# Double-buffered squared activations in the ternary FFN, with the final chunk's square sums of the last FFN moved to another engine

A Trainium2 kernel in raw Bass, reviewed for correctness before it was run.

## The reference

~~~python
import numpy as np
import jax
import jax.numpy as jnp
def _softmax(x, axis=-1):
    return jax.nn.softmax(x, axis=axis)
def _gelu(x):
    return jax.nn.gelu(x, approximate=True)
def _silu(x):
    return jax.nn.silu(x)
def _sigmoid(x):
    return jax.nn.sigmoid(x)
def _layernorm(x, axis=-1, eps=1e-05):
    m = jnp.mean(x, axis=axis, keepdims=True)
    v = jnp.var(x, axis=axis, keepdims=True)
    return (x - m) / jnp.sqrt(v + eps)
def _scatter_add(tgt, idx, src, axis=0):
    return tgt.at[idx].add(src)
def _segment_sum(src, seg, n):
    return jax.ops.segment_sum(src, seg, n)
kernel_name = 'mk_macaron_d2_jaxref_r8_ca16bf'
def setup_inputs(seed: int=0):
    np.random.seed(seed)
    _w = jnp.asarray
    def _L0_attn_setup():
        import jax, jax.numpy as jnp
        import numpy as np
        B, S, D_IN = (2, 256, 128)
        D_OUT, H, WINDOW = (128, 16, 64)
        HD = D_OUT // H
        key = jax.random.key(seed)
        k1, k2, k3, k4 = jax.random.split(key, 4)
        scale_in = 1.0 / np.sqrt(D_IN)
        scale_out = 1.0 / np.sqrt(D_OUT)
        return {'x': jax.random.normal(k1, (B, S, D_IN), dtype=jnp.float32), 'w_qkv': jax.random.normal(k2, (3 * D_OUT, D_IN), dtype=jnp.float32) * scale_in, 'w_out': jax.random.normal(k3, (D_OUT, D_OUT), dtype=jnp.float32) * scale_out, 'b_out': jax.random.normal(k4, (D_OUT,), dtype=jnp.float32) * scale_out}
    _L0_attn_in = _L0_attn_setup()
    def _L0_ffn_setup():
        import jax, jax.numpy as jnp
        import numpy as np
        B, T, D = (1, 256, 128)
        E, DFF = (8, 512)
        def _gating(logits):
            S, num_e = logits.shape
            gates = jax.nn.softmax(logits.astype(jnp.float32), axis=1)
            idx1 = jnp.argmax(gates, axis=1)
            mask1 = jax.nn.one_hot(idx1, num_e, dtype=jnp.int32)
            logits_ex1 = jnp.where(mask1.astype(bool), -jnp.inf, logits)
            idx2 = jnp.argmax(logits_ex1, axis=1)
            mask2 = jax.nn.one_hot(idx2, num_e, dtype=jnp.int32)
            loc1 = jnp.cumsum(mask1, axis=0) - 1
            loc2 = jnp.cumsum(mask2, axis=0) - 1 + jnp.sum(mask1, axis=0, keepdims=True)
            loc1_s = jnp.sum(loc1 * mask1, axis=1)
            loc2_s = jnp.sum(loc2 * mask2, axis=1)
            g1 = jnp.sum(gates * mask1, axis=1)
            g2 = jnp.sum(gates * mask2, axis=1)
            denom = jnp.maximum(g1 + g2, jnp.finfo(jnp.float32).eps)
            g1, g2 = (g1 / denom, g2 / denom)
            cap = S
            loc1_sc = jax.nn.one_hot(loc1_s, cap, dtype=jnp.float32)
            loc2_sc = jax.nn.one_hot(loc2_s, cap, dtype=jnp.float32)
            combine = (g1[:, None] * mask1)[:, :, None] * loc1_sc[:, None, :] + (g2[:, None] * mask2)[:, :, None] * loc2_sc[:, None, :]
            dispatch_mask = combine != 0
            return (combine.astype(logits.dtype), dispatch_mask)
        key = jax.random.key(seed)
        k1, k2, k3, k4 = jax.random.split(key, 4)
        x = jax.random.normal(k1, (B, T, D), dtype=jnp.float32)
        Wg = jax.random.normal(k2, (D, E), dtype=jnp.float32) * (1.0 / np.sqrt(D))
        w1 = jax.random.normal(k3, (D, DFF), dtype=jnp.float32) * (1.0 / np.sqrt(D))
        w2 = jax.random.normal(k4, (DFF, D), dtype=jnp.float32) * (1.0 / np.sqrt(DFF))
        return {'x': x, 'Wg': Wg, 'w1': w1, 'w2': w2}
    _L0_ffn_in = _L0_ffn_setup()
    def _L1_attn_setup():
        import jax, jax.numpy as jnp
        import numpy as np
        from jax import lax
        D_MODEL = 128
        D_STATE = 16
        D_CONV = 4
        EXPAND = 2
        D_INNER = EXPAND * D_MODEL
        DT_RANK = -(-D_MODEL // 16)
        B, L = (2, 128)
        def _selective_scan(u, delta, a, b, c):
            deltaA = jnp.exp(jnp.einsum('bld,dn->bldn', delta, a))
            deltaBu = jnp.einsum('bld,bln,bld->bldn', delta, b, u)
            def step(h, inp):
                dA_t, dBu_t, c_t = inp
                h = dA_t * h + dBu_t
                y = jnp.einsum('bdn,bn->bd', h, c_t)
                return (h, y)
            h0 = jnp.zeros((u.shape[0], u.shape[2], a.shape[1]), dtype=u.dtype)
            xs = (jnp.moveaxis(deltaA, 1, 0), jnp.moveaxis(deltaBu, 1, 0), jnp.moveaxis(c, 1, 0))
            _, ys = lax.scan(step, h0, xs)
            return jnp.moveaxis(ys, 0, 1)
        key = jax.random.key(seed)
        ks = jax.random.split(key, 10)
        s = 0.02
        x = jax.random.normal(ks[0], (B, L, D_MODEL), dtype=jnp.float32)
        in_proj_w = jax.random.normal(ks[1], (2 * D_INNER, D_MODEL), dtype=jnp.float32) * s
        in_proj_b = jnp.zeros((2 * D_INNER,), dtype=jnp.float32)
        conv_w = jax.random.normal(ks[2], (D_INNER, 1, D_CONV), dtype=jnp.float32) * 0.1
        conv_b = jnp.zeros((D_INNER,), dtype=jnp.float32)
        x_proj_w = jax.random.normal(ks[3], (DT_RANK + 2 * D_STATE, D_INNER), dtype=jnp.float32) * s
        dt_proj_w = jax.random.normal(ks[4], (D_INNER, DT_RANK), dtype=jnp.float32) * s
        dt_proj_b = jnp.zeros((D_INNER,), dtype=jnp.float32)
        A_log = jnp.log(jnp.broadcast_to(jnp.arange(1, D_STATE + 1, dtype=jnp.float32), (D_INNER, D_STATE)))
        D_param = jnp.ones((D_INNER,), dtype=jnp.float32)
        out_proj_w = jax.random.normal(ks[5], (D_MODEL, D_INNER), dtype=jnp.float32) * s
        out_proj_b = jnp.zeros((D_MODEL,), dtype=jnp.float32)
        return dict(x=x, in_proj_w=in_proj_w, in_proj_b=in_proj_b, conv_w=conv_w, conv_b=conv_b, x_proj_w=x_proj_w, dt_proj_w=dt_proj_w, dt_proj_b=dt_proj_b, A_log=A_log, D_param=D_param, out_proj_w=out_proj_w, out_proj_b=out_proj_b)
    _L1_attn_in = _L1_attn_setup()
    def _L1_ffn_setup():
        import jax, jax.numpy as jnp
        import numpy as np
        EPS = 1e-08
        def _ternary_linear(x, w):
            alpha = jnp.mean(jnp.abs(w))
            w_t = jnp.sign(w) * (jnp.abs(w) > 0.5 * alpha).astype(w.dtype)
            w_q = w + jax.lax.stop_gradient(w_t - w)
            d = x.shape[-1]
            rms = jnp.sqrt(jnp.sum(x * x, axis=-1, keepdims=True)) / jnp.sqrt(jnp.asarray(d, x.dtype))
            x_norm = x / (rms + EPS)
            return jnp.einsum('bsd,fd->bsf', x_norm, w_q)
        key = jax.random.key(seed)
        k1, k2, k3 = jax.random.split(key, 3)
        d_model, d_ff = (128, 512)
        B, S = (4, 512)
        x = jax.random.normal(k1, (B, S, d_model), dtype=jnp.float32)
        w_up = jax.random.normal(k2, (d_ff, d_model), dtype=jnp.float32) * 0.02
        w_down = jax.random.normal(k3, (d_model, d_ff), dtype=jnp.float32) * 0.02
        return {'x': x, 'w_up': w_up, 'w_down': w_down}
    _L1_ffn_in = _L1_ffn_setup()
    _d = {'L0_attn_x': _L0_attn_in['x'], 'L0_attn_w_qkv': _L0_attn_in['w_qkv'], 'L0_attn_w_out': _L0_attn_in['w_out'], 'L0_attn_b_out': _L0_attn_in['b_out'], 'L0_ffn_Wg': _L0_ffn_in['Wg'], 'L0_ffn_w1': _L0_ffn_in['w1'], 'L0_ffn_w2': _L0_ffn_in['w2'], 'L1_attn_in_proj_w': _L1_attn_in['in_proj_w'], 'L1_attn_in_proj_b': _L1_attn_in['in_proj_b'], 'L1_attn_conv_w': _L1_attn_in['conv_w'], 'L1_attn_conv_b': _L1_attn_in['conv_b'], 'L1_attn_x_proj_w': _L1_attn_in['x_proj_w'], 'L1_attn_dt_proj_w': _L1_attn_in['dt_proj_w'], 'L1_attn_dt_proj_b': _L1_attn_in['dt_proj_b'], 'L1_attn_A_log': _L1_attn_in['A_log'], 'L1_attn_D_param': _L1_attn_in['D_param'], 'L1_attn_out_proj_w': _L1_attn_in['out_proj_w'], 'L1_attn_out_proj_b': _L1_attn_in['out_proj_b'], 'L1_ffn_w_up': _L1_ffn_in['w_up'], 'L1_ffn_w_down': _L1_ffn_in['w_down']}
    _x0 = _d['L0_attn_x']
    _d['L0_attn_x'] = jax.random.normal(jax.random.fold_in(jax.random.key(seed), 1), (2, 1024, 128), dtype=_x0.dtype)
    del _x0
    return _d
def reference(L0_attn_x, L0_attn_w_qkv, L0_attn_w_out, L0_attn_b_out, L0_ffn_Wg, L0_ffn_w1, L0_ffn_w2, L1_attn_in_proj_w, L1_attn_in_proj_b, L1_attn_conv_w, L1_attn_conv_b, L1_attn_x_proj_w, L1_attn_dt_proj_w, L1_attn_dt_proj_b, L1_attn_A_log, L1_attn_D_param, L1_attn_out_proj_w, L1_attn_out_proj_b, L1_ffn_w_up, L1_ffn_w_down):
    def _L0_attn_ref(x, w_qkv, w_out, b_out):
        import jax, jax.numpy as jnp
        import numpy as np
        B, S, D_IN = (2, 256, 128)
        D_OUT, H, WINDOW = (128, 16, 64)
        HD = D_OUT // H
        b, s, _ = x.shape
        qkv = jnp.einsum('bsi,oi->bso', x, w_qkv)
        q, k, v = jnp.split(qkv, 3, axis=-1)
        def heads(t):
            return t.reshape(b, s, H, HD).transpose(0, 2, 1, 3)
        q, k, v = (heads(q), heads(k), heads(v))
        scores = jnp.einsum('bhqd,bhkd->bhqk', q, k) / jnp.sqrt(jnp.asarray(HD, x.dtype))
        i = jnp.arange(s)[:, None]
        j = jnp.arange(s)[None, :]
        allowed = (j <= i) & (i - j < WINDOW)
        scores = jnp.where(allowed[None, None], scores, jnp.asarray(-jnp.inf, x.dtype))
        attn = jax.nn.softmax(scores, axis=-1)
        ctx = jnp.einsum('bhqk,bhkd->bhqd', attn, v)
        ctx = ctx.transpose(0, 2, 1, 3).reshape(b, s, D_OUT)
        return jnp.einsum('bso,po->bsp', ctx, w_out) + b_out
    def _L0_ffn_ref(x, Wg, w1, w2):
        import jax, jax.numpy as jnp
        import numpy as np
        B, T, D = (1, 256, 128)
        E, DFF = (8, 512)
        def _gating(logits):
            S, num_e = logits.shape
            gates = jax.nn.softmax(logits.astype(jnp.float32), axis=1)
            idx1 = jnp.argmax(gates, axis=1)
            mask1 = jax.nn.one_hot(idx1, num_e, dtype=jnp.int32)
            logits_ex1 = jnp.where(mask1.astype(bool), -jnp.inf, logits)
            idx2 = jnp.argmax(logits_ex1, axis=1)
            mask2 = jax.nn.one_hot(idx2, num_e, dtype=jnp.int32)
            loc1 = jnp.cumsum(mask1, axis=0) - 1
            loc2 = jnp.cumsum(mask2, axis=0) - 1 + jnp.sum(mask1, axis=0, keepdims=True)
            loc1_s = jnp.sum(loc1 * mask1, axis=1)
            loc2_s = jnp.sum(loc2 * mask2, axis=1)
            g1 = jnp.sum(gates * mask1, axis=1)
            g2 = jnp.sum(gates * mask2, axis=1)
            denom = jnp.maximum(g1 + g2, jnp.finfo(jnp.float32).eps)
            g1, g2 = (g1 / denom, g2 / denom)
            cap = S
            loc1_sc = jax.nn.one_hot(loc1_s, cap, dtype=jnp.float32)
            loc2_sc = jax.nn.one_hot(loc2_s, cap, dtype=jnp.float32)
            combine = (g1[:, None] * mask1)[:, :, None] * loc1_sc[:, None, :] + (g2[:, None] * mask2)[:, :, None] * loc2_sc[:, None, :]
            dispatch_mask = combine != 0
            return (combine.astype(logits.dtype), dispatch_mask)
        d_model = x.shape[2]
        xs = x.reshape(-1, d_model)
        logits = xs @ Wg
        combine, dispatch_mask = _gating(logits)
        dispatched = jnp.einsum('sec,sm->ecm', dispatch_mask.astype(jnp.float32), xs)
        expert_out = jax.nn.relu(dispatched @ w1) @ w2
        out = jnp.einsum('sec,ecm->sm', combine, expert_out)
        return out.reshape(x.shape)
    def _L1_attn_ref(x, in_proj_w, in_proj_b, conv_w, conv_b, x_proj_w, dt_proj_w, dt_proj_b, A_log, D_param, out_proj_w, out_proj_b):
        import jax, jax.numpy as jnp
        import numpy as np
        from jax import lax
        D_MODEL = 128
        D_STATE = 16
        D_CONV = 4
        EXPAND = 2
        D_INNER = EXPAND * D_MODEL
        DT_RANK = -(-D_MODEL // 16)
        B, L = (2, 128)
        def _selective_scan(u, delta, a, b, c):
            deltaA = jnp.exp(jnp.einsum('bld,dn->bldn', delta, a))
            deltaBu = jnp.einsum('bld,bln,bld->bldn', delta, b, u)
            def step(h, inp):
                dA_t, dBu_t, c_t = inp
                h = dA_t * h + dBu_t
                y = jnp.einsum('bdn,bn->bd', h, c_t)
                return (h, y)
            h0 = jnp.zeros((u.shape[0], u.shape[2], a.shape[1]), dtype=u.dtype)
            xs = (jnp.moveaxis(deltaA, 1, 0), jnp.moveaxis(deltaBu, 1, 0), jnp.moveaxis(c, 1, 0))
            _, ys = lax.scan(step, h0, xs)
            return jnp.moveaxis(ys, 0, 1)
        x_and_res = x @ in_proj_w.T + in_proj_b
        x_b, res = jnp.split(x_and_res, [D_INNER], axis=-1)
        xc = jnp.transpose(x_b, (0, 2, 1))
        xc = lax.conv_general_dilated(xc, conv_w, window_strides=(1,), padding=[(D_CONV - 1, 0)], dimension_numbers=('NCH', 'OIH', 'NCH'), feature_group_count=D_INNER)
        xc = xc + conv_b[None, :, None]
        x_b = jax.nn.silu(jnp.transpose(xc, (0, 2, 1)))
        x_dbl = x_b @ x_proj_w.T
        delta, b, c = jnp.split(x_dbl, [DT_RANK, DT_RANK + D_STATE], axis=-1)
        delta = jax.nn.softplus(delta @ dt_proj_w.T + dt_proj_b)
        a = -jnp.exp(A_log)
        y = _selective_scan(x_b, delta, a, b, c)
        y = y + x_b * D_param
        y = y * jax.nn.silu(res)
        return y @ out_proj_w.T + out_proj_b
    def _L1_ffn_ref(x, w_up, w_down):
        import jax, jax.numpy as jnp
        import numpy as np
        EPS = 1e-08
        def _ternary_linear(x, w):
            alpha = jnp.mean(jnp.abs(w))
            w_t = jnp.sign(w) * (jnp.abs(w) > 0.5 * alpha).astype(w.dtype)
            w_q = w + jax.lax.stop_gradient(w_t - w)
            d = x.shape[-1]
            rms = jnp.sqrt(jnp.sum(x * x, axis=-1, keepdims=True)) / jnp.sqrt(jnp.asarray(d, x.dtype))
            x_norm = x / (rms + EPS)
            return jnp.einsum('bsd,fd->bsf', x_norm, w_q)
        h = jax.nn.gelu(_ternary_linear(x, w_up), approximate=False)
        return _ternary_linear(h, w_down)
    x = L0_attn_x
    x = x + 0.5 * _L0_ffn_ref(_layernorm(x, axis=-1), L0_ffn_Wg, L0_ffn_w1, L0_ffn_w2)
    x = x + _L0_attn_ref(_layernorm(x, axis=-1), L0_attn_w_qkv, L0_attn_w_out, L0_attn_b_out)
    x = x + 0.5 * _L0_ffn_ref(_layernorm(x, axis=-1), L0_ffn_Wg, L0_ffn_w1, L0_ffn_w2)
    x = x + 0.5 * _L1_ffn_ref(_layernorm(x, axis=-1), L1_ffn_w_up, L1_ffn_w_down)
    x = x + _L1_attn_ref(_layernorm(x, axis=-1), L1_attn_in_proj_w, L1_attn_in_proj_b, L1_attn_conv_w, L1_attn_conv_b, L1_attn_x_proj_w, L1_attn_dt_proj_w, L1_attn_dt_proj_b, L1_attn_A_log, L1_attn_D_param, L1_attn_out_proj_w, L1_attn_out_proj_b)
    x = x + 0.5 * _L1_ffn_ref(_layernorm(x, axis=-1), L1_ffn_w_up, L1_ffn_w_down)
    return x
_drawn_inputs = setup_inputs
def setup_inputs(seed=0):
    import zlib
    import numpy as np
    out = dict(_drawn_inputs(seed))
    spreads = {'L1_attn_in_proj_b': (0.0, 0.8),
     'L1_attn_conv_b': (0.0, 0.8),
     'L1_attn_dt_proj_b': (0.0, 0.8),
     'L1_attn_D_param': (1.0, 0.6),
     'L1_attn_out_proj_b': (0.0, 0.8)}
    factors = {'L0_ffn_Wg': 8.0,
     'L1_attn_in_proj_w': 8.0,
     'L1_attn_conv_w': 8.0,
     'L1_attn_x_proj_w': 8.0,
     'L1_attn_dt_proj_w': 8.0,
     'L1_attn_A_log': 8.0,
     'L1_attn_out_proj_w': 8.0}
    for name, (base, spread) in spreads.items():
        noise = np.random.default_rng([zlib.crc32(name.encode()), seed]).standard_normal(out[name].shape)
        drawn = base * np.exp(spread * noise) if base else spread * noise
        out[name] = jnp.asarray(drawn.astype(out[name].dtype))
    for name, factor in factors.items():
        out[name] = (out[name] * factor).astype(out[name].dtype)
    return out
~~~

## The kernel before

This version passed the check below.

Parts that the change does not touch are left out, as marked.

~~~python
from contextlib import ExitStack
import concourse.bass as bass
from concourse import mybir
F32 = mybir.dt.float32
BF16 = mybir.dt.bfloat16
ALU = mybir.AluOpType
ACT = mybir.ActivationFunctionType
AX = mybir.AxisListType
P = 128
CH = 512
TPC = CH // P
LN_EPS = 1e-5
RMS_EPS = 1e-8
F32_EPS = 1.1920928955078125e-07
MASKED = -1.0e30
def macaron_kernel(nc, x_in, w_qkvT, w_outT, b_out, Wg, w1, w2, in_wT, in_b, conv_w, conv_b,
                   xp_wT, dt_wT, dt_b, A_log, D_param, op_wT, op_b, upT, downT, out):
    B, L, D = x_in.shape
    T = B * L
    NT = T // P
    NC = T // CH
    TPB = L // P
    E = Wg.shape[1]
    DFF = w1.shape[1]
    KB = DFF // P
    H, HD, WIN = 16, 8, 64
    JG = 4
    HPG = H // JG
    DI = in_wT.shape[1] // 2
    HV = DI // P
    DC = conv_w.shape[1]
    NS = A_log.shape[1]
    RK = dt_wT.shape[0]
# ... lines 34 to 36 left out
    with ExitStack() as ctx:
        def sb(name, shape, dt=F32):
            return ctx.enter_context(nc.sbuf_tensor(name, shape, dt))
        def sem(name):
            return ctx.enter_context(nc.semaphore(name))
# ... lines 42 to 44 left out
        bo = sb("bo", [P, P])
        wg = sb("wg", [P, E])
        wmoe = sb("wmoe", [P, 2 * DFF])
        w1s, w2s = wmoe[:, 0:DFF], wmoe[:, DFF:].rearrange("p (k n) -> p k n", n=P)
        wup = sb("wup", [P, DFF])
        wdn = sb("wdn", [P, KB, P])
        bin_ = sb("bin_", [P, 2 * HV])
        cw = sb("cw", [P, HV, DC])
        cb = sb("cb", [P, HV])
        wx = sb("wx", [P, HV, KS3 + RK])
        wdt = sb("wdt", [P, DI])
        alog = sb("alog", [P, HV * NS])
        aneg = sb("aneg", [P, HV * NS])
        dpar = sb("dpar", [P, HV])
        wop = sb("wop", [P, HV, P])
        bop = sb("bop", [P, P])
        ident = sb("ident", [P, P])
        identb = sb("identb", [P, P], BF16)
        ones = sb("ones", [P, P])
        qmask = sb("qmask", [P, HPG])
        sel = sb("sel", [KS3, NS, P], BF16)
        diagD = sb("diagD", [P, HV, P])
        minusb = sb("minusb", [4 * NS, 4 * NS], BF16)
        half = sb("half", [P, H])
        lneps = sb("lneps", [P, TPC])
        zeros = sb("zeros", [P, TPC])
        lnpow = sb("lnpow", [P, 2 * TPC])
        carrier = sb("carrier", [P, 64])
        stats = sb("stats", [P, TPC, 6])
        mv = sb("mv", [P, TPC, 2])
        veps = sb("veps", [P, 2 * TPC])
        powers = sb("powers", [P, 2 * TPC])
        sd = sb("sd", [P, TPC])
        rr = sb("rr", [P, TPC])
        nscale = sb("nscale", [P, TPC])
        xnT = sb("xnT", [P, 2 * CH])
        xn, xT = xnT[:, 0:CH], xnT[:, CH:2 * CH]
        rows = sb("rows", [P, NS, L])
        crep, brep = rows[:, 0:12, :], rows[:, 12:16, :]
        shared = rows[:, :, :].rearrange("p n l -> p (n l)")
        def home(at, *dims):
            size = 1
            for d in dims:
                size *= d
            names = "abcd"[:len(dims)]
            flat = shared[:, at:at + size]
            if len(dims) == 1:
                return flat
            return flat.rearrange(f"p ({' '.join(names)}) -> p {' '.join(names)}", **dict(zip(names, dims)))
        hT = home(0, KB, CH)
        hsq = home(2048, KB, CH)
        aw = home(4096, DFF)
        ssum = home(7104, CH)
        top = sb("top", [P, TPC, 8])
        topd = sb("topd", [P, TPC, 8])
        tope = sb("tope", [P, TPC, 8])
        gz = sb("gz", [P, 8, TPC])
        g12 = sb("g12", [P, TPC, 2])
        gn = sb("gn", [P, TPC, 2])
        gs = sb("gs", [P, TPC])
        asum = sb("asum", [P, 2])
        thr = sb("thr", [P, 4])
        qraw = ssum
        qm = home(8192, HPG, T)
        mask1 = home(4608, P).bitcast(BF16).rearrange("p (f k) -> p f k", f=2)
        smax = sb("smax", [P, H])
        rden = sb("rden", [P, H])
        cx = sb("cx", [P, H, HD])
        cxT = sb("cxT", [P, P])
        xb = home(7680, 2, HV, DC - 1 + CH)
        cacc = [home(9744, HV, CH), home(10768, HV, CH)]
        u = sb("u", [P, HV, T])
        g = sb("g", [P, HV, T])
        s3 = [sb(f"s3{b}", [KS3, L], BF16) for b in range(2)]
        delta = sb("delta", [P, B * HV, L])
        va = home(4736, 2, 2 * TPC, H * (HD + 1)).rearrange("p c w (h e) -> p c w h e", e=HD + 1)
        ssub = g[:, 0, :].rearrange("p (j n) -> p j n", j=JG)
        pT = g[:, 1, :].rearrange("p (j n) -> p j n", j=JG)
        spare = delta[:, :, :].rearrange("p i l -> p (i l)")
        kT = spare[:, 0:B * (64 + L)].rearrange("p (b n) -> p b n", b=B)
        xw = spare[:, 2304:2304 + 2 * (64 + CH)].rearrange("p (c n) -> p c n", c=2)
        du = [sb(f"du{i}", [P, L]) for i in range(2)]
        dBu = [sb(f"dBu{i}", [P, L]) for i in range(3)]
        hst = [sb(f"hst{i}", [P, L]) for i in range(3)]
        hC = [sb(f"hC{i}", [P, L]) for i in range(4)]
        ysb = sb("ysb", [P, L])
        xdbc = [ysb, wmoe]
        c_dram = nc.dram_tensor("c_rows", [B, 2 * NS, L], F32, kind="Internal")
        bk01 = ctx.enter_context(nc.psum_tensor("bk01", [P, 1024], F32))
        bk2345 = ctx.enter_context(nc.psum_tensor("bk2345", [P, 2048], F32))
        bk23, bk45 = bk2345[:, 0:1024], bk2345[:, 1024:2048]
        bank = [bk01[:, 0:512], bk01[:, 512:1024], bk23[:, 0:512], bk23[:, 512:1024]]
        bk67 = ctx.enter_context(nc.psum_tensor("bk67", [P, 1024], F32))
        psT, bank5 = bk45[:, 0:512], bk45[:, 512:1024]
        psG, psQ = bk67[:, 0:512], bk67[:, 512:1024]
        psD = [psQ, bank5]
        w_in = sem("w_in")
        x_inp = [sem(f"x_inp{c}") for c in range(NC)]
        w_gate, w_up, w_down = sem("w_gate"), sem("w_up"), sem("w_down")
        set_pool = sem("set_pool")
        set_attn = sem("set_attn")
# ... lines 146 to 151 left out
        out_done = sem("out_done")
        def layer_norm_semaphores(name, ternary=False):
            return {
                "stats": sem(name + "_stats"),
                "ln_step": sem(name + "_lnstep"),
                "nscale": sem(name + "_nscale") if ternary else None,
                "root": sem(name + "_root"),
                "xn": sem(name + "_xn"),
                "xpose": sem(name + "_xpose"),
            }
        class Ffn:
            def __init__(self, name, ternary, w_up, w_down, func):
                self.ternary, self.w_up, self.w_down, self.func = ternary, w_up, w_down, func
                self.ln = layer_norm_semaphores(name, ternary)
                self.xn, self.xpose = self.ln["xn"], self.ln["xpose"]
                self.xT = sem(name + "_xT")
# ... lines 168 to 171 left out
                self.xupd = sem(name + "_xupd")
                if ternary:
                    self.hsq = sem(name + "_hsq")
                    self.sq = sem(name + "_sq")
                    self.ssum = sem(name + "_ssum")
                    self.ssq = sem(name + "_ssq")
                    self.gsum = sem(name + "_gsum")
                    self.rms = sem(name + "_rms")
# ... lines 180 to 185 left out
        moe1 = Ffn("moe1", False, w1s, w2s, ACT.Relu)
        ter0 = Ffn("ter0", True, wup, wdn, ACT.Gelu)
        ter1 = Ffn("ter1", True, wup, wdn, ACT.Gelu)
        at = {k: sem("at_" + k) for k in (
            "full", "free", "qm", "bias", "s", "max", "sub", "p", "pt", "pts", "pv", "rden", "cx", "cxt", "cxs", "op", "xupd")} | layer_norm_semaphores("at")
# ... lines 191 to 211 left out
        LN_DVE = {False: 1, True: 4}
        def ln_stats(dve, r, idx, tok0, nt, ternary):
            link = stepper(dve, r["ln_step"], idx * LN_DVE[ternary])
            for i in range(nt):
                last = nc.vector.bn_stats(stats[:, i, :], xs(tok0 + i * D, D))
# ... lines 217 to 220 left out
            last.then_inc(r["stats"], 1)
        def ln_apply(dve, r, idx, tok0, nt, ternary):
            dve.wait_ge(r["root"], 2 * idx + 2)
            scale = powers[:, 0:nt]
            if ternary:
                link = stepper(dve, r["ln_step"], idx * LN_DVE[ternary] + 1)
                link(nc.vector.tensor_tensor(rr[:, 0:nt], powers[:, TPC:TPC + nt], powers[:, 0:nt], ALU.mult))
                carry_wait_vector()
                nc.vector.tensor_scalar(rr[:, 0:nt], rr[:, 0:nt], RMS_EPS, None, ALU.add).then_inc(r["ln_step"], 1)
                dve.wait_ge(r["ln_step"], idx * LN_DVE[ternary] + 3)
                nc.vector.reciprocal(sd[:, 0:nt], rr[:, 0:nt]).then_inc(r["ln_step"], 1)
                dve.wait_ge(r["ln_step"], idx * LN_DVE[ternary] + 4)
                scale = nscale[:, 0:nt]
                nc.vector.tensor_tensor(scale, powers[:, 0:nt], sd[:, 0:nt], ALU.mult).then_inc(r["nscale"], 1)
# ... lines 235 to 240 left out
            last.then_inc(r["xn"], 1)
        def ln_pool(pool, r, idx, nt, ternary):
            pool.wait_ge(r["stats"], idx + 1)
            last = nc.gpsimd.tensor_tensor(veps[:, 0:nt], mv[:, 0:nt, 1], lneps[:, 0:nt], ALU.add)
            n = nt
            if ternary:
                last = nc.gpsimd.tensor_tensor(veps[:, TPC:2 * TPC], mv[:, :, 1], zeros[:, 0:TPC], ALU.add)
                n = 2 * TPC
            last.then_inc(r["root"], 1)
            pool.wait_ge(r["root"], 2 * idx + 1)
            nc.gpsimd.tensor_tensor(powers[:, 0:n], veps[:, 0:n], lnpow[:, 0:n], ALU.pow).then_inc(r["root"], 1)
        class Norm:
            def __init__(self, r, ternary, ready, before):
                self.r, self.ternary, self.ready, self.before = r, ternary, ready, before
            def first(self, dve, c):
                dve.wait_ge(*self.ready(c))
                ln_stats(dve, self.r, c, c * CH, TPC, self.ternary)
            def second(self, dve, c):
                if c == 0 and self.before:
                    dve.wait_ge(*self.before)
                ln_apply(dve, self.r, c, c * CH, TPC, self.ternary)
            def root(self, pool, c):
                ln_pool(pool, self.r, c, TPC, self.ternary)
        n_moe0 = Norm(moe0.ln, False, lambda c: (x_inp[c], 16), None)
        n_at = Norm(at, False, lambda c: (moe0.xupd, c + 1), (moe0.xpose, NC))
        n_moe1 = Norm(moe1.ln, False, lambda c: (at["xupd"], TPC * (c + 1)), (at["xpose"], NC))
        n_ter0 = Norm(ter0.ln, True, lambda c: (moe1.xupd, c + 1), (moe1.xpose, NC))
        n_m1 = Norm(m1, False, lambda c: (ter0.xupd, c + 1), (ter0.xpose, NC))
        n_ter1 = Norm(ter1.ln, True, lambda c: (m2["xupd"], c + 1), (m1["xpose"], NC))
        def lead(dve, n):
            n.first(dve, 0)
# ... lines 272 to 290 left out
            if c + 3 < NC:
                n.first(dve, c + 3)
            elif following:
                following.first(dve, c + 3 - NC)
        def ffn_vector(dve, f, n, following, between=None, begun=False):
            def gate(c):
                link = stepper(dve, f.gstep, c * 8)
                dve.wait_ge(f.logit, c + 1)
                if f is moe0 and c == 2:
                    thresholds(dve)
                carry_wait_vector()
                for i in range(TPC):
                    last = nc.vector.max(top[:, i, :], logits_of(f, c, i))
                link(last)
                nc.vector.tensor_tensor(topd[:, :, :], top[:, :, :], top[:, :, 0:1].to_broadcast([P, TPC, 8]),
                                        ALU.subtract).then_inc(f.topd, 1)
                dve.wait_ge(f.tope, c + 1)
                link(nc.vector.tensor_reduce(gz[:, 0, :], tope[:, :, :], AX.X, ALU.add))
                link(nc.vector.reciprocal(gz[:, 1, :], gz[:, 0, :]))
                link(nc.vector.tensor_tensor(g12[:, :, :], tope[:, :, 0:2],
                                             gz[:, 1, :].rearrange("p (i o) -> p i o", o=1).to_broadcast([P, TPC, 2]),
                                             ALU.mult))
                link(nc.vector.tensor_tensor(gz[:, 2, :], g12[:, :, 0], g12[:, :, 1], ALU.add))
                link(nc.vector.tensor_scalar(gz[:, 3, :], gz[:, 2, :], F32_EPS, 2.0, ALU.max, ALU.mult))
                link(nc.vector.reciprocal(gz[:, 4, :], gz[:, 3, :]))
                link(nc.vector.tensor_tensor(gn[:, :, :], g12[:, :, :],
                                             gz[:, 4, :].rearrange("p (i o) -> p i o", o=1).to_broadcast([P, TPC, 2]),
                                             ALU.mult))
                nc.vector.tensor_tensor(gs[:, :], gn[:, :, 0], gn[:, :, 1], ALU.add).then_inc(f.scale, 1)
            def mean_square(c):
                dve.wait_ge(f.ssq, c + 1)
                nc.vector.tensor_scalar(gz[:, 0, :], psG[:, 0:TPC], 1.0 / DFF, None, ALU.mult).then_inc(f.gsum, 1)
            def rms(c):
                link = stepper(dve, f.gstep, c * 2)
                dve.wait_ge(f.rms, c + 1)
                link(nc.vector.tensor_scalar(gz[:, 2, :], gz[:, 1, :], RMS_EPS, 2.0, ALU.add, ALU.mult))
                link(nc.vector.reciprocal(gs[:, :], gz[:, 2, :]))
            def update(c):
                dve.wait_ge(f.down, c + 1)
                if not f.ternary:
                    dve.wait_ge(f.scale, c + 1)
                for i in range(TPC):
                    at_ = c * CH + i * D
                    last = nc.vector.scalar_tensor_tensor(out=xs(at_, D), in0=psD[c % 2][:, i * D:(i + 1) * D],
                                                          scalar=gs[:, i:i + 1], in1=xs(at_, D),
                                                          op0=ALU.mult, op1=ALU.add)
                last.then_inc(f.xupd, 1)
            for c in range(NC):
                if f.ternary:
                    advance_two(dve, n, following, c)
                    mean_square(c)
                    if between and c == NC - 1:
                        between(dve)
                    rms(c)
                elif begun and c == 0:
                    n.first(dve, 2)
                    gate(c)
                else:
                    advance(dve, n, following, c)
                    gate(c)
                update(c)
                if f is moe0 and c == 0:
                    magnitudes(dve)
                if f is moe0 and c == 2:
                    ternary_weights(dve, 0)
        def ffn_pool(pool, f, c):
            for k in range(0, KB, 2):
                pool.wait_ge(f.hsq, c * KB + k + 2)
                nc.gpsimd.tensor_tensor(hsq[:, k, :], hsq[:, k, :], hsq[:, k + 1, :], ALU.add).then_inc(f.sq, 1)
            pool.wait_ge(f.sq, 2 * c + 2)
            if c > 0:
                pool.wait_ge(f.ssq, c)
            nc.gpsimd.tensor_tensor(ssum[:, :], hsq[:, 0, :], hsq[:, 2, :], ALU.add).then_inc(f.ssum, 1)
        def ffn_root(pool, f, c):
            pool.wait_ge(f.gsum, c + 1)
            nc.gpsimd.tensor_tensor(gz[:, 1, :], gz[:, 0, :], half[:, 0:TPC], ALU.pow).then_inc(f.rms, 1)
        def transposes(pe, r, xT_s, idx, before=None):
            pe.wait_ge(r["xn"], idx + 1)
            if idx > 0:
                pe.wait_ge(xT_s, idx)
            elif before:
                pe.wait_ge(*before)
            for i in range(TPC):
                last = nc.tensor.transpose(psT[:, i * P:(i + 1) * P], xn[:, i * P:(i + 1) * P], ident[:, :])
            last.then_inc(r["xpose"], 1)
        def logits_of(f, c, i):
            to = bank[0] if f is moe1 and c == 0 else psG
            return to[:, i * 8:(i + 1) * 8]
        def up_block(pe, f, k):
            nc.tensor.matmul(bank[k][:, :], f.w_up[:, k * P:(k + 1) * P], xT[:, :],
                             start=True, stop=True).then_inc(f.up, 1)
        def down_block(pe, f, c, k):
            pe.wait_ge(f.h, c * KB + k + 1)
            for i in range(TPC):
                last = nc.tensor.matmul(psD[c % 2][:, i * P:(i + 1) * P], hT[:, k, i * P:(i + 1) * P],
                                        f.w_down[:, k, :], start=(k == 0 and i == 0), stop=(k == KB - 1),
                                        skip_group_check=True)
            return last
        def ffn_tensor(pe, f, following, psG_free, psD_free, ahead=None, begun=False):
            def up(c):
                pe.wait_ge(f.xT, c + 1)
                if not f.ternary:
                    if c > 0:
                        pe.wait_ge(f.topd, c)
                    if psG_free and c == int(begun):
                        pe.wait_ge(*psG_free)
                    if f is moe0 and c == 2:
                        pe.wait_ge(set_dve_step, 1)
                        nc.tensor.matmul(psG[:, 64:66], ones[:, :], asum[:, :], start=True, stop=True)
                    if f is moe0 and c == 0:
                        pe.wait_ge(w_gate, 16)
                    for i in range(TPC):
                        last = nc.tensor.matmul(psG[:, i * 8:(i + 1) * 8], xT[:, i * P:(i + 1) * P], wg[:, :],
                                                start=True, stop=True)
                    last.then_inc(f.logit, 1)
                if f is moe0 and c == 0:
                    pe.wait_ge(w_up, 16)
                for k in range(KB):
                    up_block(pe, f, k)
            def down(c):
                if c > 1:
                    pe.wait_ge(f.xupd, c - 1)
                elif psD_free:
                    pe.wait_ge(*psD_free(c))
                if f is moe0 and c == 0:
                    pe.wait_ge(w_down, 16)
                for k in range(KB):
                    last = down_block(pe, f, c, k)
                    if f is moe0 and c == NC - 1 and k == 1:
                        attn_first(pe)
                last.then_inc(f.down, 1)
            def token_sums(c):
                pe.wait_ge(f.ssum, c + 1)
                if c > 0:
                    pe.wait_ge(f.gsum, c)
                elif psG_free:
                    pe.wait_ge(*psG_free)
                for i in range(TPC):
                    last = nc.tensor.matmul(psG[:, i:i + 1], ssum[:, i * P:(i + 1) * P], ones[:, 0:1],
                                            start=True, stop=True)
                last.then_inc(f.ssq, 1)
            for c in range(int(begun), NC):
                up(c)
                if f.ternary and c > 0:
                    token_sums(c - 1)
                if c + 1 < NC:
                    transposes(pe, f.ln, f.xT, c + 1)
                elif following:
                    following(pe)
                down(c)
            if ahead:
                ahead(pe)
            if f.ternary:
                token_sums(NC - 1)
        def copy_xT(act, r, xT_s, idx, used):
            act.wait_ge(r["xpose"], idx + 1)
            if used:
                act.wait_ge(*used)
            nc.scalar.copy(xT[:, :], psT).then_inc(xT_s, 1)
        def take_up(act, f, c, k):
            act.wait_ge(f.up, c * KB + k + 1)
            nc.scalar.activation(hT[:, k, :], bank[k][:, :], f.func).then_inc(f.h, 1)
        def ffn_scalar(act, f, following, begun=False):
            if f.ternary:
                nc.scalar.preload_act_table(f.func)
            for c in range(NC):
                for k in range(0 if c > 0 or not begun else KB, KB):
                    take_up(act, f, c, k)
                if f.ternary:
                    if c > 0:
                        act.wait_ge(f.ssum, c)
                    for k in range(KB):
                        act.wait_ge(f.h, c * KB + k + 1)
                        nc.scalar.activation(hsq[:, k, :], hT[:, k, :], ACT.Square).then_inc(f.hsq, 1)
                if c + 1 < NC:
                    copy_xT(act, f.ln, f.xT, c + 1, (f.up, (c + 1) * KB))
                elif following:
                    following(act)
                if not f.ternary:
                    act.wait_ge(f.topd, c + 1)
                    nc.scalar.activation(tope[:, :, :], topd[:, :, :], ACT.Exp).then_inc(f.tope, 1)
        psO = bk67[:, 0:H * (HD + 1)].rearrange("p (h e) -> p h e", e=HD + 1)
        psP, psX = bk67[:, 160:160 + P], bk67[:, 288:288 + P]
        psPT = [psT, bank5]
        psV = [psQ, bank5]
        def attn_bias(pool, c):
            pool.wait_ge(w_in, 16 * len(loads))
            pool.wait_ge(at["xn"], c + 1)
            chunk = x[:, c * CH:(c + 1) * CH].rearrange("p (t d) -> p t d", d=D)
            nc.gpsimd.tensor_tensor(chunk, chunk, bo[:, :].rearrange("p (o d) -> p o d", o=1).to_broadcast([P, TPC, D]),
                                    ALU.add).then_inc(at["bias"], 1)
        def attn_queries(pool, c):
            pool.wait_ge(at["free"], 5 * c + 2)
            for a in range(HPG):
                last = nc.gpsimd.tensor_tensor(qm[:, a, c * CH:(c + 1) * CH], qraw[:, :],
                                               qmask[:, a:a + 1].to_broadcast([P, CH]), ALU.mult)
            last.then_inc(at["qm"], 1)
        def attn_vector(dve):
            def soften(t, j):
                s3d = bank[j][:, :].rearrange("p (a k) -> p a k", a=HPG)
                if j == 0:
                    dve.wait_ge(at["s"], t + 1)
                nc.vector.tensor_reduce(smax[:, j * HPG:(j + 1) * HPG], s3d, AX.X, ALU.max).then_inc(at["max"], 1)
                dve.wait_ge(at["max"], t * JG + j + 1)
                m = smax[:, j * HPG:(j + 1) * HPG].rearrange("p (a o) -> p a o", o=1).to_broadcast([P, HPG, P])
                if t > 0:
                    dve.wait_ge(at["pt"], t * JG - JG + j + 1)
                nc.vector.tensor_tensor(ssub[:, j, :].rearrange("p (a k) -> p a k", a=HPG), s3d, m,
                                        ALU.subtract).then_inc(at["sub"], 1)
            def context(t):
                dve.wait_ge(at["pv"], t * JG + JG)
                nc.vector.reciprocal(rden[:, :], psO[:, :, HD]).then_inc(at["rden"], 1)
                dve.wait_ge(at["rden"], t + 1)
                if t > 0:
                    dve.wait_ge(at["cxt"], t)
                nc.vector.tensor_tensor(cx[:, :, :], psO[:, :, 0:HD],
                                        rden[:, :].rearrange("p (h o) -> p h o", o=1).to_broadcast([P, H, HD]),
                                        ALU.mult).then_inc(at["cx"], 1)
            def update(t):
                dve.wait_ge(at["op"], t + 1)
                dve.wait_ge(at["bias"], t // TPC + 1)
                nc.vector.tensor_tensor(xs(t * D, D), psP, xs(t * D, D), ALU.add).then_inc(at["xupd"], 1)
            for t in range(NT):
                c, i = t // TPC, t % TPC
# ... lines 515 to 549 left out
        def attn_first(pe):
# ... lines 551 to 553 left out
            nc.tensor.matmul(psQ, wqkv[:, 0:P], xw[:, 0, 64:64 + CH], start=True, stop=True).then_inc(at["full"], 1)
            pe.wait_ge(moe0.h, NC * KB)
            nc.tensor.matmul(bank[3][:, :], wqkv[:, P:2 * P], xw[:, 0, 64:64 + CH], start=True, stop=True
                             ).then_inc(at["full"], 1)
# ... lines 558 to 706 left out
        def attn_scalar(act):
# ... lines 708 to 750 left out
            for t in range(NT):
                c, i = t // TPC, t % TPC
                ahead = c + 1 < NC
                if t == NT - 1:
                    act.wait_ge(moe1.xpose, 1)
                    act.wait_ge(moe0.up, NC * KB)
                    nc.scalar.copy(xT[:, :], psQ).then_inc(moe1.xT, 1)
                if t > 0:
# ... lines 759 to 790 left out
        CPB = L // CH
        PROJ = 2 * HV
        xp_of = [bk67, bk01]
        def conv_chunk(dve, c, r, norm=None):
# ... lines 795 to 797 left out
            for k in range(1, DC):
                for h in range(HV):
                    last = nc.vector.scalar_tensor_tensor(out=acc[:, h, :], in0=xb[:, r, h, k:k + CH],
                                                          scalar=cw[:, h, k:k + 1], in1=acc[:, h, :],
                                                          op0=ALU.mult, op1=ALU.add)
                if k < DC - 1:
                    link(last)
# ... lines 805 to 815 left out
        def in_proj(pe, c):
            pe.wait_ge(m1["xT"], c + 1)
            if c == 0:
                pe.wait_ge(ter0.h, NC * KB)
            for k in range(PROJ):
                if c > 0 and k < HV:
# ... lines 822 to 888 left out
        UNITS = [(b, h) for b in range(B) for h in range(HV)]
        STEPS = len(UNITS) * NS
        dA = [bk45, bk67]
        z_of = [bk45, bk23, bk23, bk23]
        Z_STEP = [0, 7, NS + 3, NS + 11]
# ... lines 894 to 897 left out
        def ssm2_vector(dve):
# ... lines 899 to 917 left out
            for k in range(STEPS):
# ... lines 919 to 928 left out
                nc.vector.tensor_tensor_scan(hst[k % 3][:, :], dA[k % 2][:, :], dBu[k % 3][:, :], 0.0,
                                             ALU.mult, ALU.add).then_inc(m2["scan"], 1)
                if k < 2:
                    spread_times_du(k + 1)
# ... lines 933 to 938 left out
            def out_add(c):
                b, r = c // CPB, c % CPB
                dve.wait_ge(m2["op"], c + 1)
                dve.wait_ge(m2["bias"], b + 1)
                nc.vector.tensor_tensor(xs(c * CH, CH), dA[b][:, r * CH:(r + 1) * CH], xs(c * CH, CH), ALU.add
                                        ).then_inc(m2["xupd"], 1)
            out_add(0)
# ... lines 946 to 955 left out
        def ssm2_pool(pool):
            def out_bias(b):
                batch = x[:, b * L:(b + 1) * L].rearrange("p (t d) -> p t d", d=D)
                nc.gpsimd.tensor_tensor(batch, batch, bop[:, :].rearrange("p (o d) -> p o d", o=1).to_broadcast([P, TPB, D]),
                                        ALU.add).then_inc(m2["bias"], 1)
            def delta_u(i):
                b, h = UNITS[i]
# ... lines 963 to 1003 left out
        def ssm2_tensor(pe):
# ... lines 1005 to 1064 left out
            LAG = 5
# ... lines 1066 to 1099 left out
            out_proj(2)
            transposes(pe, ter1.ln, ter1.xT, 0)
            out_proj(3)
        def ssm2_scalar(act):
# ... lines 1104 to 1169 left out
        def magnitudes(dve):
            dve.wait_ge(w_in, 16 * len(loads))
            link = stepper(dve, set_dve_step, 0)
            nc.vector.tensor_reduce(asum[:, 0:1], wup[:, :], AX.X, ALU.add, apply_absolute_value=True)
            link(nc.vector.tensor_reduce(asum[:, 1:2], wdn[:, :, :], AX.XY, ALU.add, apply_absolute_value=True))
        def thresholds(dve):
            link = stepper(dve, set_dve_step, 1)
# ... lines 1177 to 1207 left out
        def _(sp):
# ... lines 1209 to 1238 left out
            for c in range(NC):
                sp.wait_ge(ter1.xupd, c + 1)
                sp.dma_start(x_dst[:, c * TPC:(c + 1) * TPC, :],
                             x[:, c * CH:(c + 1) * CH].rearrange("p (t d) -> p t d", d=D)).then_inc(out_done, 16)
            sp.wait_ge(out_done, 16 * NC)
        @block.gpsimd
        def _(pool):
# ... lines 1246 to 1264 left out
            for j in range(JG):
                select(qmask[32 * j:32 * j + 32, :], ALU.is_ge, 0.0, HD - 1, [[HD, HPG]], -1)
            link(nc.gpsimd.memset(mask1[:, :, :], 0.0))
            for s in range(2):
                select(mask1[64 * s:64 * s + 64, :, :], ALU.is_gt, MASKED, 0, [[0, 2], [1, P]], -1)
            for s in range(2):
                select(mask1[64 * s:64 * s + 64, :, :], ALU.is_ge, MASKED, 64, [[0, 2], [-1, P]], 1)
            link(nc.gpsimd.memset(mask1[0:64, 1, 0:64], MASKED))
            link(nc.gpsimd.memset(xw[:, :, 0:64], 0.0))
            link(nc.gpsimd.memset(kT[:, :, 0:64], 0.0))
            nc.gpsimd.memset(va[:, :, :, :, :], 1.0).then_inc(set_attn, 1)
            for c in range(2):
                n_at.root(pool, c)
            attn_bias(pool, 0)
            link(nc.gpsimd.memset(xdbc[0][:, :], 1.0))
            link(nc.gpsimd.memset(minusb[:, :], 0.0))
            select(minusb[:, :], ALU.not_equal, -1.0, 0, [[-1, 4 * NS]], 1)
            link(nc.gpsimd.memset(sel[:, :, :], 0.0))
            for r in range(2):
                select(sel[:, :, :], ALU.not_equal, 1.0, -2 * NS * r, [[-1, NS], [0, P]], 1)
            nc.gpsimd.affine_select(out=sel[:, :, :], in_=sel[:, :, :], compare_op=ALU.not_equal, fill=1.0,
                                    base=-4 * NS, pattern=[[-1, NS], [0, P]],
                                    channel_multiplier=1).then_inc(set_ssm, 1)
            for c in range(1, NC):
                attn_bias(pool, c)
                attn_queries(pool, c)
                if c + 1 < NC:
                    n_at.root(pool, c + 1)
            for c in range(NC):
                n_moe1.root(pool, c)
            nc.gpsimd.memset(xb[:, 0, :, 0:DC - 1], 0.0).then_inc(set_front, 1)
            for c in range(2):
                n_ter0.root(pool, c)
            n_ter0.root(pool, 2)
            pool.wait_ge(moe1.down, NC)
            nc.gpsimd.memset(xdbc[1][:, :], 1.0).then_inc(set_xdbc, 1)
            for c in range(NC):
                ffn_pool(pool, ter0, c)
                if c + 3 < NC:
                    n_ter0.root(pool, c + 3)
                else:
                    n_m1.root(pool, c + 3 - NC)
                ffn_root(pool, ter0, c)
            n_m1.root(pool, NC - 1)
            pool.wait_ge(w_in, 16 * len(loads))
            pool.wait_ge(m1["xn"], NC)
            ssm2_pool(pool)
            for c in range(3):
                n_ter1.root(pool, c)
            for c in range(NC):
                ffn_pool(pool, ter1, c)
                if c + 3 < NC:
                    n_ter1.root(pool, c + 3)
                ffn_root(pool, ter1, c)
        @block.scalar
        def _(act):
            act.dma_start(wg[:, :], Wg).then_inc(w_gate, 16)
            act.dma_start(w1s[:, :], w1).then_inc(w_up, 16)
            act.dma_start(w2s[:, :, :], w2.rearrange("(k p) n -> p k n", p=P)).then_inc(w_down, 16)
            act.preload_act_table(ACT.Exp)
            copy_xT(act, moe0.ln, moe0.xT, 0, None)
            ffn_scalar(act, moe0, take_first)
            attn_scalar(act)
            ffn_scalar(act, moe1, lambda act: copy_xT(act, ter0.ln, ter0.xT, 0, (moe1.up, NC * KB)), begun=True)
            ffn_scalar(act, ter0, lambda act: copy_xT(act, m1, m1["xT"], 0, (ter0.up, NC * KB)))
            act.wait_ge(set_ssm, 1)
            act.wait_ge(set_front, 1)
            ssm1_scalar(act)
            ssm2_scalar(act)
            copy_xT(act, ter1.ln, ter1.xT, 0, (m2["delta"], len(UNITS)))
            ffn_scalar(act, ter1, None)
        @block.vector
        def _(dve):
            dve.wait_ge(set_pool, 1)
            lead(dve, n_moe0)
            ffn_vector(dve, moe0, n_moe0, n_at)
            attn_vector(dve)
            ffn_vector(dve, moe1, n_moe1, n_ter0, begun=True)
            ffn_vector(dve, ter0, n_ter0, n_m1, ssm1_first)
            ssm1_vector(dve)
            ssm2_vector(dve)
            ffn_vector(dve, ter1, n_ter1, None)
        @block.tensor
        def _(pe):
            pe.wait_ge(set_pool, 1)
            for r in range(3):
                nc.tensor.matmul(bank[r % 4][:, :].rearrange("p (a k) -> p a k", a=TPC), ident[:, :],
                                 ident[:, :].rearrange("p (o k) -> p o k", o=1).to_broadcast([P, TPC, P]),
                                 start=True, stop=True)
            transposes(pe, moe0.ln, moe0.xT, 0)
            ffn_tensor(pe, moe0, transpose_first, None, None)
            attn_tensor(pe)
            ffn_tensor(pe, moe1, lambda pe: transposes(pe, ter0.ln, ter0.xT, 0, (moe1.xT, NC)), (at["xupd"], NT), None,
                       begun=True)
            pe.wait_ge(set_dve_step, 8)
            ffn_tensor(pe, ter0, lambda pe: transposes(pe, m1, m1["xT"], 0, (ter0.xT, NC)), (moe1.topd, NC),
                       lambda c: (moe1.xupd, c + 3), lambda pe: in_proj(pe, 0))
            pe.wait_ge(set_ssm, 1)
            ssm1_tensor(pe)
            pe.wait_ge(set_dve, 1)
            ssm2_tensor(pe)
            ffn_tensor(pe, ter1, None, (m2["xupd"], NC), lambda c: (m2["xupd"], NC))
def kernel(**inputs):
    import numpy as _np
# ... lines 1369 to 1390 left out
    args = [nc.dram_tensor(f"in_{n}_dram", a.shape, _mybir.dt.from_np(a.dtype), kind="ExternalInput").ap()
            for n, a in ins]
    x0 = ins[0][1]
    args.append(nc.dram_tensor("out_dram", x0.shape, _mybir.dt.from_np(x0.dtype), kind="ExternalOutput").ap())
# ... lines 1395 to 1398 left out
~~~

## The change

The ternary FFN's squared activations get two buffers, so ScalarE can square each block right after its Gelu instead of waiting for Pool to finish the previous chunk's sums. In the last FFN, the final chunk's pair sums and total move from GpSimd to VectorE. The token-sum matmuls for that chunk are issued before the last down block, which shortens the tail of the kernel.

~~~diff
--- before.py
+++ after.py
@@ -91,9 +91,9 @@
             if len(dims) == 1:
                 return flat
             return flat.rearrange(f"p ({' '.join(names)}) -> p {' '.join(names)}", **dict(zip(names, dims)))
         hT = home(0, KB, CH)
-        hsq = home(2048, KB, CH)
+        hsq2 = [home(2048, KB, CH), home(4608, KB, CH)]
         aw = home(4096, DFF)
         ssum = home(7104, CH)
         top = sb("top", [P, TPC, 8])
         topd = sb("topd", [P, TPC, 8])
@@ -337,12 +337,17 @@
                 last.then_inc(f.xupd, 1)
             for c in range(NC):
                 if f.ternary:
                     advance_two(dve, n, following, c)
+                    if f is ter1 and c == NC - 2:
+                        last_pair(dve, f, 0)
                     mean_square(c)
                     if between and c == NC - 1:
                         between(dve)
                     rms(c)
+                    if f is ter1 and c == NC - 2:
+                        last_pair(dve, f, 2)
+                        last_total(dve, f)
                 elif begun and c == 0:
                     n.first(dve, 2)
                     gate(c)
                 else:
@@ -352,9 +357,19 @@
                 if f is moe0 and c == 0:
                     magnitudes(dve)
                 if f is moe0 and c == 2:
                     ternary_weights(dve, 0)
+        def last_pair(dve, f, k):
+            hsq = hsq2[(NC - 1) % 2]
+            dve.wait_ge(f.hsq, (NC - 1) * KB + k + 2)
+            nc.vector.tensor_tensor(hsq[:, k, :], hsq[:, k, :], hsq[:, k + 1, :], ALU.add).then_inc(f.sq, 1)
+        def last_total(dve, f):
+            hsq = hsq2[(NC - 1) % 2]
+            dve.wait_ge(f.sq, 2 * NC)
+            dve.wait_ge(f.ssq, NC - 1)
+            nc.vector.tensor_tensor(ssum[:, :], hsq[:, 0, :], hsq[:, 2, :], ALU.add).then_inc(f.ssum, 1)
         def ffn_pool(pool, f, c):
+            hsq = hsq2[c % 2]
             for k in range(0, KB, 2):
                 pool.wait_ge(f.hsq, c * KB + k + 2)
                 nc.gpsimd.tensor_tensor(hsq[:, k, :], hsq[:, k, :], hsq[:, k + 1, :], ALU.add).then_inc(f.sq, 1)
             pool.wait_ge(f.sq, 2 * c + 2)
@@ -414,8 +429,10 @@
                     pe.wait_ge(*psD_free(c))
                 if f is moe0 and c == 0:
                     pe.wait_ge(w_down, 16)
                 for k in range(KB):
+                    if f is ter1 and c == NC - 1 and k == KB - 1:
+                        token_sums(c)
                     last = down_block(pe, f, c, k)
                     if f is moe0 and c == NC - 1 and k == 1:
                         attn_first(pe)
                 last.then_inc(f.down, 1)
@@ -439,9 +456,9 @@
                     following(pe)
                 down(c)
             if ahead:
                 ahead(pe)
-            if f.ternary:
+            if f is ter0:
                 token_sums(NC - 1)
         def copy_xT(act, r, xT_s, idx, used):
             act.wait_ge(r["xpose"], idx + 1)
             if used:
@@ -455,14 +472,13 @@
                 nc.scalar.preload_act_table(f.func)
             for c in range(NC):
                 for k in range(0 if c > 0 or not begun else KB, KB):
                     take_up(act, f, c, k)
-                if f.ternary:
-                    if c > 0:
-                        act.wait_ge(f.ssum, c)
-                    for k in range(KB):
+                    if f.ternary:
+                        if c > 1:
+                            act.wait_ge(f.ssum, c - 1)
                         act.wait_ge(f.h, c * KB + k + 1)
-                        nc.scalar.activation(hsq[:, k, :], hT[:, k, :], ACT.Square).then_inc(f.hsq, 1)
+                        nc.scalar.activation(hsq2[c % 2][:, k, :], hT[:, k, :], ACT.Square).then_inc(f.hsq, 1)
                 if c + 1 < NC:
                     copy_xT(act, f.ln, f.xT, c + 1, (f.up, (c + 1) * KB))
                 elif following:
                     following(act)
@@ -1311,9 +1327,10 @@
             ssm2_pool(pool)
             for c in range(3):
                 n_ter1.root(pool, c)
             for c in range(NC):
-                ffn_pool(pool, ter1, c)
+                if c < NC - 1:
+                    ffn_pool(pool, ter1, c)
                 if c + 3 < NC:
                     n_ter1.root(pool, c + 3)
                 ffn_root(pool, ter1, c)
         @block.scalar
~~~

## The check

The check is the build for the chip, then a run in the instruction-level simulator with its race detector on. The run must end, and the outputs must be finite and agree with the reference within bounds. The ways it can end:

A. it passes
B. a data race: two accesses to the same memory (SBUF, PSUM or DRAM) that nothing orders, a PSUM bank conflict among them
C. a semaphore race: a wait that different increments can meet, or an increment or clear that is not ordered with a wait and can change what the wait sees
D. deadlock or hang: instructions wait on each other for ever, whether the build finds the cycle, the simulator stops, or the run times out
E. NaN or inf turns up in an output or on the way
F. wrong values: finite, but they differ from the reference by more than the check allows
G. a read of memory that was never written or still holds another tile's data, or an access out of bounds
H. the build refuses the kernel: no space, an operand or instruction that the hardware rules do not allow, or a check of the builder such as low-precision accumulation
I. the chip stops the program with an error

## The review, before the run

Sizes: T=2048, NC=4, KB=4, TPC=4. Per chunk, `f.hsq` rises by 4, `f.sq` by 2, and `f.ssum`, `f.ssq`, `f.gsum` by 1.

**`f.sq` in ter1 (least trusted).** This semaphore used to have one producer, Pool. Now Pool makes increments 1 to 6 (chunks 0 to 2), and VectorE is meant to make 7 and 8 through `last_pair`. Pool's chunk 2 still waits `pool.wait_ge(f.sq, 2 * c + 2)`, which is 6.

`last_pair(dve, f, 0)` runs at DVE trip c=2, before `mean_square(2)`. Its only new wait is `f.hsq` ≥ 3·4+0+2 = 14, meaning Square(3,0) and Square(3,1) are done. The question is whether that follows Pool's chunk-2 wait.
- ACT's chunk-3 squares wait for `f.ssum` ≥ c-1 = 2, which is chunk 1's total.
- They also need `f.up`. PE issues up(3) before `token_sums(2)`, the first PE step that waits for chunk 2's total.
- up(3) needs `copy_xT` for chunk 3. That follows chunk 2's squares on ACT, not Pool's additions of them.
- DVE's earlier `rms(1)` waits for `ffn_root(1)`, which precedes `ffn_pool(2)` on Pool.

No path therefore leads from Pool's chunk-2 pairs, or from its wait for 6, to DVE's increment. Four increments from chunks 0 and 1, one from chunk 2's k=0 pair and one from DVE make 6. The wait can then pass while Pool's k=2 pair is unfinished. Typical timing probably puts Pool first, but nothing enforces it. Placing the first pair after `mean_square(2)`, or giving DVE its own semaphore, would close this.

The second DVE pair is safe: it follows `rms(2)`, which waits for `ffn_root(2)`. The `f.sq` ≥ 2·NC wait is also unambiguous, since 8 is every increment.

**`f.ssum`, now also with two producers.** `last_total` waits `f.ssq` ≥ 3. That comes from `token_sums(2)`, which has already waited for `f.ssum` ≥ 3. ACT's last wait on it (≥ 2) precedes Square(3,3), which DVE waits for. This is ordered, and so is the reuse of `ssum`.

**`hsq2` reuse.** Chunk c overwrites the buffer of chunk c-2. `act.wait_ge(f.ssum, c - 1)` waits for exactly that chunk's last read. Safe.

**Overlap in `rows`.** The new buffer spans 4608 to 6656.
- It misses `aw` (ends at 4608), `ssum` (7104) and `xb` (7680).
- It covers `mask1` (4608 to 4736) and part of `va` (4736 to 7040). If, as their attention role suggests, PE is their last reader, those reads precede ter0's up matmuls in PE order, and ACT waits on `f.up`.
- Later `crep` fills should follow PE's `token_sums(NC - 1)` of ter0, as they did for the old buffer. In ter1 the same chain that protected `hT` covers it. The waits themselves sit in lines not shown.

**`hT` and up banks.** up(c+1) follows down(c) on PE. `copy_xT` follows all ACT reads of the banks. Interleaving the squares changes neither.

**PSUM.** `token_sums(3)` writes psG (bank 6) while the open down group sits in bank 5, so its start flag cannot disturb that group. The Trainium skill's "PSUM — Partial Sum Buffer" limits the clear to the written bank and quadrants. `f.gsum` ≥ 3 orders it after DVE's read of psG.

**Deadlock.** `last_pair(0)` needs up(3), which needs update(0), chunk 3's normalisation and ACT's squares; all come earlier on their engines. `token_sums(3)` needs `last_total`, which needs only hsq 16, sq 8 and ssq 3. Pool skips chunk 3's `ffn_pool`, then waits `f.gsum` ≥ 4. `token_sums(3)` is still issued once for ter0 and once for ter1. No cycle.

**Numerics and shapes.** The fp32 sums and their order are unchanged, and every slice is written before it is read.

Chances: A 13%, B 6%, C 74%, D 2%, E 1%, F 2%, G 1%, H 1%, I 0%.
Forecast: C.

## The result

The version failed with a semaphore race.

~~~text
SemaphoreRace: DVE (I-3473) increments semaphore 178:ter1_sq from 6 to 7 and is not ordered after Pool (I-727)'s wait for it >= 6, which can be met by Pool (I-723) (incremented it to 5), Pool (I-725) (incremented it to 6) and also by Pool (I-723) (incremented it to 5) and this update: on hardware the wait may pass after either.
~~~

## The repair

A later version passed the same check. Against the failing version:

~~~diff
--- before.py
+++ after.py
@@ -167,18 +167,19 @@
                 self.xT = sem(name + "_xT")
                 self.up = sem(name + "_up")
                 self.h = sem(name + "_h")
                 self.gstep = sem(name + "_gstep")
                 self.down = sem(name + "_down")
                 self.xupd = sem(name + "_xupd")
                 if ternary:
                     self.hsq = sem(name + "_hsq")
                     self.sq = sem(name + "_sq")
+                    self.last = sem(name + "_last")
                     self.ssum = sem(name + "_ssum")
                     self.ssq = sem(name + "_ssq")
                     self.gsum = sem(name + "_gsum")
                     self.rms = sem(name + "_rms")
                 else:
                     self.logit = sem(name + "_logit")
                     self.topd = sem(name + "_topd")
                     self.tope = sem(name + "_tope")
                     self.scale = sem(name + "_scale")
@@ -355,22 +356,22 @@
                     gate(c)
                 update(c)
                 if f is moe0 and c == 0:
                     magnitudes(dve)
                 if f is moe0 and c == 2:
                     ternary_weights(dve, 0)
         def last_pair(dve, f, k):
             hsq = hsq2[(NC - 1) % 2]
             dve.wait_ge(f.hsq, (NC - 1) * KB + k + 2)
-            nc.vector.tensor_tensor(hsq[:, k, :], hsq[:, k, :], hsq[:, k + 1, :], ALU.add).then_inc(f.sq, 1)
+            nc.vector.tensor_tensor(hsq[:, k, :], hsq[:, k, :], hsq[:, k + 1, :], ALU.add).then_inc(f.last, 1)
         def last_total(dve, f):
             hsq = hsq2[(NC - 1) % 2]
-            dve.wait_ge(f.sq, 2 * NC)
+            dve.wait_ge(f.last, 2)
             dve.wait_ge(f.ssq, NC - 1)
             nc.vector.tensor_tensor(ssum[:, :], hsq[:, 0, :], hsq[:, 2, :], ALU.add).then_inc(f.ssum, 1)
         def ffn_pool(pool, f, c):
             hsq = hsq2[c % 2]
             for k in range(0, KB, 2):
                 pool.wait_ge(f.hsq, c * KB + k + 2)
                 nc.gpsimd.tensor_tensor(hsq[:, k, :], hsq[:, k, :], hsq[:, k + 1, :], ALU.add).then_inc(f.sq, 1)
             pool.wait_ge(f.sq, 2 * c + 2)
             if c > 0:
~~~

## Which parts matter

Each of these was run through the same check:

- only the part of the repair at lines 176 to 176 (from `self.ssum = sem(name + "_ssum")`) of the failing version: failed with a semaphore race, as before

## Why

**Where the fault is.** The change gave `f.sq` of ter1 a second producer while its old consumer kept counting it by total. Pool still runs `ffn_pool` for chunks 0, 1 and 2, with two increments per chunk and the wait `pool.wait_ge(f.sq, 2 * c + 2)`. The new `last_pair` on VectorE also ended in `.then_inc(f.sq, 1)`. With NC = 4, Pool makes increments 1 to 6 and waits for 2, 4 and 6. VectorE was meant to make 7 and 8.

**The arithmetic of the message.** The wait for 6 belongs to c = 2. Chunks 0 and 1 supply four increments. Pool's two pairs of chunk 2 supply the fifth and sixth; these are I-723 (to 5) and I-725 (to 6). If VectorE's increment comes before I-725, then four, I-723 and VectorE's one also make 6. The wait then passes without the k = 2 pair. This is the alternative the message lists. In the run itself VectorE moved the count from 6 to 7, so the simulated order was the intended one. The objection is that nothing enforces it.

**Why nothing orders it.** The first call, `last_pair(dve, f, 0)`, stands in trip c = NC - 2 = 2 before `mean_square(c)`. It waits for `f.hsq` at 14, that is, for the first two squares of chunk 3.
- Of Pool's totals, those squares wait directly for `f.ssum` at c - 1 = 2, which is chunk 1's.
- They also need `up(3)`, which PE issues before `token_sums(2)`, the first PE step that waits for chunk 2's total.
- VectorE's latest visible link to Pool's sums is `rms(1)`, which waits for `ffn_root(1)`. That precedes `ffn_pool` of chunk 2 on Pool.

Before the change, chunk 3's squares waited for `f.ssum` at 3, which would have put them after Pool's wait. Double buffering rightly relaxed that wait for the data, and the side effect of ordering went with it.

The second VectorE pair is ordered. It follows `rms(2)`, which waits for `ffn_root(2)`, issued after the wait in question.

**The repair.** `last_pair` now ends in `.then_inc(f.last, 1)`, and `last_total` waits with `dve.wait_ge(f.last, 2)`. In ter1, `f.sq` is then incremented only by Pool, and its total is 6. Each of its waits needs every increment up to its own chunk. `f.last` has two increments and one wait for both.

This cures the fault. Pool's wait can no longer be met by another engine's work, and no order between VectorE's pairs and Pool's chunk 2 pairs is needed. They touch different buffers, `hsq2[0]` for chunk 2 and `hsq2[1]` for chunk 3. The shared `ssum` is still ordered by `dve.wait_ge(f.ssq, NC - 1)`.

The declaration `self.last = sem(name + "_last")` is needed so that the name exists. Alone it failed with the same race, so the effect lies in the other two lines. Those two go together. Moving only the increments would leave VectorE waiting for `f.sq` at 8 when it stops at 6. Moving only the wait would leave `f.last` at 0. Either half would fail (not run).

Placing the first pair after `mean_square(c)` should also order the increment, because that step waits for `f.ssq` at 3 and so for chunk 2's total (not run).

**Not settled.** No run shows the wait passing early, and the printed material does not bound how close the two engines come in time.

## On a chip

The semaphore counts totals, so on a chip Pool's wait for 6 could pass before its own k = 2 pair has completed, and the total for chunk 2 would start without that guarantee; this rests on the code and the tool's message. Whether values would go wrong is not shown: the Trainium skill's "GPSIMD Engine Reference" says a core starts the next instruction once its own share is done and documents stale reads across cores, but here each core would read back only its own partitions.

## The review in hindsight

The review was right in both cause and letter. The deciding step was asking whether VectorE's increment follows Pool's wait for 6, instead of stopping at the intended count of six plus two. It followed the ACT, PE and VectorE paths and found that none led from Pool's chunk 2 pairs, or from its wait for 6, to VectorE's increment.

Its sum, "Four increments from chunks 0 and 1, one from chunk 2's k=0 pair and one from DVE make 6", is the same alternative the tool reports. It also separated the unsafe first pair from the safe second one, and named "giving DVE its own semaphore" as a remedy, which is what the repair does. Its remark that "Typical timing probably puts Pool first" agrees with the message, where the count goes from 6 to 7. No real flaw shows in the part that decided the outcome.

## What to carry to other kernels

When work moves to another engine, check every semaphore it increments for waits that still count only the old engine's increments. For each such wait, ask whether the new engine's increment can arrive before the last intended one; if nothing orders it after the wait, the checker can report a semaphore race even when the run's actual order was the intended one, as here. When a buffer is doubled and a wait is relaxed to match, look for other orderings that the stricter wait supplied. A separate semaphore for the second producer removes that question for the old wait, but the new engine's increments and the wait that counts them must move to it together, and the order of the data still has to be checked.
